# A change to a kernel

A Trainium2 kernel in raw Bass. Each change is traced through the code before it is run; then its result is given, and at the end why.

## The inputs

The reference program's inputs, by name, type and shape:

~~~text
x: float32 [2, 512, 128]
ctx_1024: float32 [2, 77, 128]
mask_Bx1xSxS2_if1: int32 [2, 1, 512, 77]
g_xattn: float32 [4]
g_ffn: float32 [4]
L0_xattn_Wq: float32 [128, 128]
L0_xattn_bq: float32 [128]
L0_xattn_Wo: float32 [128, 128]
L0_xattn_bo: float32 [128]
L0_ffn_w1: float32 [128, 512]
L0_ffn_b1: float32 [512]
L0_ffn_w2: float32 [512, 128]
L0_ffn_b2: float32 [128]
L1_xattn_Wq: float32 [128, 128]
L1_xattn_bq: float32 [128]
L1_xattn_Wk: float32 [128, 8]
L1_xattn_bk: float32 [8]
L1_xattn_Wv: float32 [128, 8]
L1_xattn_bv: float32 [8]
L1_xattn_Wo: float32 [128, 128]
L1_xattn_bo: float32 [128]
L1_ffn_gate_w: float32 [16, 128]
L1_ffn_w_gate_up: float32 [16, 128, 128]
L1_ffn_w_down: float32 [16, 64, 128]
L1_ffn_shared_w_gate: float32 [352, 128]
L1_ffn_shared_w_up: float32 [352, 128]
L1_ffn_shared_w_down: float32 [128, 352]
L1_ffn_shared_gate_w: float32 [1, 128]
L2_xattn_wq: float32 [128, 128]
L2_xattn_bq: float32 [128]
L2_xattn_wk: float32 [128, 128]
L2_xattn_bk: float32 [128]
L2_xattn_wv: float32 [128, 128]
L2_xattn_bv: float32 [128]
L2_xattn_wo: float32 [128, 128]
L2_xattn_bo: float32 [128]
L2_ffn_router_w: float32 [32, 128]
L2_ffn_router_b: float32 [32]
L2_ffn_weights1: float32 [32, 128, 32]
L2_ffn_bias1: float32 [32, 32]
L2_ffn_weights2: float32 [32, 32, 128]
L2_ffn_bias2: float32 [32, 128]
L3_xattn_Wq: float32 [128, 128]
L3_xattn_Wk: float32 [128, 128]
L3_xattn_Wv: float32 [128, 128]
L3_xattn_gru_wi: float32 [384, 128]
L3_xattn_gru_wh: float32 [384, 128]
L3_xattn_gru_bi: float32 [384]
L3_xattn_gru_bh: float32 [384]
L3_xattn_slot_norm_w: float32 [128]
L3_xattn_input_norm_w: float32 [128]
L3_ffn_rhs: float32 [128, 128]
~~~

## The kernel

This version passes the check below. Parts that the changes do not touch are left out, as marked.

~~~python
from contextlib import ExitStack
import numpy as np
import concourse.bass as bass
from concourse import mybir
ALU = mybir.AluOpType
ACT = mybir.ActivationFunctionType
AX = mybir.AxisListType
F32 = mybir.dt.float32
F32R = mybir.dt.float32r
BF16 = mybir.dt.bfloat16
I32 = mybir.dt.int32
P = 128
B = 2
S = 512
D = 128
T = S // P
# ... lines 17 to 39 left out
ROUND = 1.5 * 2.0 ** 23
# ... lines 41 to 59 left out
    at, out = 0, {}
# ... lines 61 to 83 left out
SHARED = len(SHC)
# ... lines 85 to 88 left out
        self.key, self.us, self.after = key, us, after
        self.engine, self.phase, self.half, self.args = key[0], key[1], key[2], key[3:]
        self.later, self.left, self.end = 0.0, us, None
def all_steps():
    steps = {}
    def chain(b):
        def step(phase, *args, after=(), then=None, **takes):
            previous = list(after)
            for engine, us in takes.items():
                key = engine, phase, b, *args
                steps[key] = Step(key, us, previous + (then or {}).get(engine, []))
                previous = [key]
# ... lines 101 to 107 left out
def prepare_steps(step):
    at = of(PREPARATION)
    step("keys_in", 0, pe=0.3, act=0.3, dve=1.66, pool=1.7)
    step("mask_parts", dve=0.9)
    step("masks", after=[at("dve", "mask_parts")], pe=0.87, act=0.96)
    for layer in range(3):
        before = [at("dve", "values_in", layer - 1)] if layer else [at("dve", "keys_in", 0)]
        step("values_in", layer, then={"dve": before}, pe=1.4, dve=1.25)
    for layer in (1, 2):
        step("keys_in", layer, after=[at("pe", "keys_in", layer - 1)], then={"dve": [at("dve", "keys_in", layer - 1)]},
             pe=0.3, act=0.33, dve=1.22, pool=1.7)
    step("out_bias", act=0.1)
    step("out_bias", pe=0.67)
    step("out_bias", after=[at("act", "out_bias"), at("pe", "out_bias")], dve=1.7)
    step("slots_in", 0, act=2.0, dve=2.6)
    step("slots_in", 1, after=[at("dve", "slots_in", 0)], pe=0.25, act=0.3)
    step("slots_in", 2, after=[at("act", "slots_in", 1)], pe=0.55, act=0.55)
    step("slots_in", 2, dve=1.13)
    step("slots_in", 3, after=[at("act", "slots_in", 2)], pe=2.8, act=1.0)
    step("slots_in", 3, after=[at("pe", "slots_in", 3)], dve=0.3)
    step("slots_in", 4, after=[at("dve", "slots_in", 2)], pe=0.55, act=0.45)
    step("slots_in", 4, after=[at("pe", "slots_in", 4)], dve=0.2)
def half_steps(b, step):
    at, prepared = of(b), of(PREPARATION)
    def in_order(engine, phase, *args):
        return [at(engine, phase, *args[:-1], args[-1] - 1)] if args[-1] else []
    def norm(stage, after=()):
        for h in range(2):
            step("norm", stage, h, after=list(after) + in_order("dve", "norm", stage, h),
                 then={"pool": in_order("pool", "norm", stage, h)}, dve=0.62, pool=0.9)
        if stage < 7:
# ... lines 139 to 147 stand in the diff
        step(phase, c, after=after + in_order("pe", phase, c), pe=0.9 if c else 1.12,
             **({"act": 0.5} if (phase, c) == ("down2", chunks - 1) else {}))
    def attention(stage, layer):
        bias(stage)
        turn(stage)
        step("query", layer, after=[at("act", "turn", stage)], then={"act": [prepared("act", "keys_in", 0)]},
             pe=0.86, act=0.58, dve=0.65)
        for t in range(T):
            ready = [at("act", "query", layer), prepared("dve", "keys_in", layer)]
            if not layer:
                ready.append(prepared("dve", "mask_parts"))
            step("maxima", layer, t, after=ready + in_order("pe", "maxima", layer, t),
                 then={"dve": in_order("dve", "maxima", layer, t)}, pe=0.25 if layer else 0.88, dve=1.53)
        step("max_rows", layer, after=[at("dve", "maxima", layer, T - 1)], pe=0.45, act=0.5)
        for j in range(NJ):
            ready = [at("act", "max_rows", layer), at("dve", "query", layer), prepared("pool", "keys_in", layer)]
            if not layer:
                ready.append(prepared("act", "masks"))
            step("scores", layer, j, after=ready + in_order("pe", "scores", layer, j), pe=0.95 if layer else 1.95, act=1.95)
        for j in range(NJ):
            evicted = {"act": 0.5} if j == NJ - 1 else {}
            for phase, made in (("sums", 0), ("values", layer)):
                step(phase, layer, j, after=[at("act", "scores", layer, j), prepared("dve", "values_in", made)]
                     + in_order("pe", phase, layer, j), pe=0.86, **evicted)
        step("sum_rows", layer, after=[at("act", "sums", layer, NJ - 1)], pe=0.44, dve=0.92)
        step("spread", layer, after=[at("dve", "sum_rows", layer)], then={"dve": [at("act", "values", layer, NJ - 1)]},
             pe=0.44, dve=0.6)
        step("project", stage, layer, after=[at("dve", "spread", layer)], then={"dve": [at("pool", "bias", stage)]},
             pe=0.88, dve=0.65)
        norm(stage + 1, [at("dve", "project", stage, layer)])
    norm(0)
    attention(0, 0)
    bias(1)
    turn(1)
    for m in range(C0):
        step("hidden0", m, after=[at("act", "turn", 1)] + in_order("pe", "hidden0", m), pe=0.86,
             **{"act" if m % 2 else "dve": 0.62})
        down("down0", m, C0, [at("act" if m % 2 else "dve", "hidden0", m)])
    step("back", 1, after=[at("pe", "down0", C0 - 1), at("pool", "bias", 1)], dve=0.65)
    norm(2, [at("dve", "back", 1)])
    attention(2, 1)
    turn(3)
    step("gates1", after=[at("act", "turn", 3)], pe=0.92, dve=3.0, act=0.2)
    step("weights_turn", after=[at("act", "gates1")], dve=1.97, pe=0.43, act=0.5)
    for k in range(PIECES):
        step("gate", k, after=[at("act", "turn", 3)] + in_order("pe", "gate", k),
             then={"act": in_order("act", "gate", k) + ([at("dve", "up", k - 2)] if k > 1 else [])}, pe=0.86, act=0.5)
        step("up", k, after=[at("act", "turn", 3)] + in_order("pe", "up", k),
             then={"dve": in_order("dve", "up", k) + [at("act", "gate", k)]}, pe=0.86, dve=0.6)
# ... lines 197 to 199 left out
    for c in range(C1):
        step("weigh", c, after=[at("act", "weights_turn"), prepared("act", "slots_in", 0)] + in_order("pe", "weigh", c),
             then={"dve": [at("dve", "up", SHARED + c)]}, pe=0.22, dve=0.6)
        down("down1", c, C1, [at("dve", "weigh", c)])
    step("back", 3, after=[at("pe", "down1", C1 - 1)], dve=0.65)
    norm(4, [at("dve", "back_shared"), at("dve", "back", 3)])
    attention(4, 2)
    turn(5)
    step("router", after=[at("act", "turn", 5)], pe=0.92, dve=1.74)
    step("choice_turn", after=[at("dve", "router")], pe=0.43, act=0.5, dve=0.33)
    for c in range(C2):
        step("hidden2", c, after=[at("act", "turn", 5)] + in_order("pe", "hidden2", c), pe=0.86)
# ... lines 212 to 216 left out
    norm(6, [at("dve", "back", 5)])
    step("slot_rows", after=[at("pe", "down2", C2)], pool=0.4)
    for it in range(ITERS):
        new = [at("dve", "gru_end", it - 1) if it else at("dve", "norm_end", 6, 1)]
        step("square", it, after=new, act=1.1, pool=1.2)
        step("slots_turn", it, after=new, pe=0.44, act=0.5)
        step("slot_products", it, after=[at("act", "slots_turn", it), prepared("dve", "slots_in", 3)],
             then={"dve": [at("pool", "square", it)]}, pe=0.92, dve=0.39)
        step("slot_scores", it, after=[at("dve", "slot_products", it)], then={"act": [at("pool", "slot_rows")]},
             pe=0.44, dve=0.6, act=0.6)
        for i in range(3):
            reader = "act" if i < 2 else "dve"
            step("hidden", it, i, after=[at("act", "slots_turn", it), prepared("act", "slots_in", 4)]
                 + in_order("pe", "hidden", it, i), then={"act": in_order("act", "hidden", it, i)}, pe=0.89,
                 **{reader: 0.54 if i < 2 else 0.6})
        step("slot_inverse", it, after=[at("act", "slot_scores", it), prepared("act", "slots_in", 3)], dve=0.5)
        for t in range(T):
            step("gru", it, t, after=[at("dve", "slot_inverse", it)] + in_order("pe", "gru", it, t),
# ... lines 235 to 242 stand in the diff
    step("quantised", after=[at("dve", "turn", 7), prepared("dve", "slots_in", 4)], pe=0.25, dve=1.83)
def schedule():
    steps = all_steps()
    for b, tenths in LATER.items():
# ... lines 247 to 256 left out
    banks = BankTurn()
    drained, fillers, tiled = {}, {}, "whole"
# ... lines 259 to 276 left out
        _, at, st = best
# ... lines 278 to 313 left out
        bank = self.deal([("idle", None)], drained)[0][0][1]
# ... lines 315 to 317 left out
        for name, bank in dealt:
# ... lines 319 to 323 left out
def units_of(phase, b, args):
    if phase == "keys_in":
        return [(("k", *args), "act")]
    if phase == "values_in":
        return [(("v", *args, j), "dve") for j in range(NJ)]
    if phase == "masks":
        return [(("mask_t", i), "act") for i in range(B)]
    if phase == "slots_in":
        return [[], [(("pn_t",), "act")], [(("kproj",), "act"), (("vproj",), "act")],
# ... lines 333 to 339 stand in the diff
        return [(("p", args[0], b, args[1], g), "act") for g in range(LANES)]
    if phase in OF_CHUNKS:
        return [((OF_CHUNKS[phase], args[0], b), "act")] if args[1] == 0 else []
    if phase == "hidden0":
# ... lines 344 to 354 left out
    if phase == "gru":
        return [(("u", args[0], b, args[1]), "dve")]
    one = {"query": ("q", "dve"), "max_rows": ("max_t", "act"), "sum_rows": ("sum_t", "dve"), "spread": ("inv", "dve"),
           "out_bias": ("obias", "dve"), "gates1": ("gates1", "dve"), "weights_turn": ("comb_t", "act"),
# ... lines 359 to 378 left out
class Banks:
    def __init__(self, psum, filled, drained):
        self.psum, self.filled, self.drained = psum, filled, drained
        self.bank_of, self.before, self.filled_at, self.drained_at = {}, {}, {}, {}
        for phase, b, args in ORDERS["pe"]:
# ... lines 384 to 395 left out
    def bank(self, *name):
        return self.psum[:, self.bank_of[name], :]
    def full(self, *name):
        return self.filled, self.filled_at[name]
    def emptied(self, *name):
        return self.drained_at[name]
# ... lines 402 to 405 left out
def program(nc, a, out):
    with ExitStack() as ctx:
        def sb(name, shape, dt=F32):
            return ctx.enter_context(nc.sbuf_tensor(name, shape, dt))
# ... lines 410 to 444 left out
        def half(name):
            lo, hi = halves_at[name]
            return halves[:, lo:hi]
        ident = const("ident")
# ... lines 449 to 454 stand in the diff
        mask_t = sb("mask_t", [CTX, B, S], BF16)
        gain = sb("gain", [P, 8])
        gbias = sb("gbias", [P, 4, D])
        k_t = sb("k_t", [P, 3, B, CTX])
# ... lines 459 to 483 left out
        mv = sb("mv", [P, B, T, 2])
        nw = sb("nw", [P, B, 3, T])
        xn = sb("xn", [P, B, T, D])
        xn_t = sb("xn_t", [P, B, S])
# ... lines 488 to 495 left out
        wide = sb("wide", [P, B, max(C1 + len(SHC), LANES * NJ), S])
# ... lines 497 to 505 left out
        slots = xn
        pv_t, sum_t = q_u, xn_t
        lhs_q = nothot_t
# ... lines 509 to 516 left out
        tr, tz, nn, kept = by_tile(wide[:, :, 7, :]), by_tile(wide[:, :, 8, :]), by_tile(xn_t), by_tile(q_u)
# ... lines 518 to 525 left out
        drained = {"act": sem("bank_drained_by_act"), "dve": sem("bank_drained_by_dve")}
# ... lines 527 to 529 left out
        dve_step = sem("dve_step")
        pool_step = sem("pool_step")
        act_step = sem("act_step")
# ... lines 533 to 543 left out
        def per_half(name):
            return [sem(f"{name}_{b}") for b in range(B)]
        var_ready = per_half("var_ready")
        xn_rstd_ready = per_half("xn_rstd_ready")
        xn_ready = per_half("xn_ready")
        q_hi_ready = per_half("q_hi_ready")
        rinv_ready = per_half("rinv_ready")
        bias_added = per_half("bias_added")
        gap_ready = per_half("gap_ready")
        second_ready = per_half("second_ready")
        comb_ready = per_half("comb_ready")
        hot_ready = per_half("hot_ready")
        nothot_ready = per_half("nothot_ready")
        sq_ready = per_half("sq_ready")
        rstd_ready = per_half("rstd_ready")
        nmax_ready = per_half("nmax_ready")
        vw_ready = per_half("vw_ready")
        slot_rows_ready = per_half("slot_rows_ready")
# ... lines 562 to 567 stand in the diff
        stored = sem("stored")
        banks = Banks(psum, filled, drained)
        BIASED = {0: 0, 1: 1, 2: 2, 4: 3}
        GAIN_OF = [0, 4, 1, 5, 2, 6, 3, 7]
        block = ctx.enter_context(nc.Block())
        @block.sync
        def _(sp):
# ... lines 575 to 604 left out
            for b in range(B):
                sp.wait_ge(*banks.full("out", 1, b))
# ... lines 607 to 617 left out
        def _(pool):
            G = nc.gpsimd
            steps = [0]
            def link(ins):
                steps[0] += 1
                ins.then_inc(pool_step, 1)
                pool.wait_ge(pool_step, steps[0])
            def norm(b, stage, h):
                tiles = slice(2 * h, 2 * h + 2)
                pool.wait_ge(var_ready[b], 2 * stage + h + 1)
                link(G.tensor_scalar(nw[:, b, 0, tiles], mv[:, b, tiles, 1], LN_EPS, None, ALU.add))
                G.tensor_tensor(nw[:, b, 2, tiles], nw[:, b, 0, tiles], minus_half[:, tiles], ALU.pow)\
                 .then_inc(xn_rstd_ready[b], 1)
            def bias(b, stage):
                if stage == 0:
                    pool.wait_ge(*banks.emptied("obias", PREPARATION))
                pool.wait_ge(xn_ready[b], T * (stage + 1))
                G.tensor_tensor(x[:, b, :, :], x[:, b, :, :],
                                gbias[:, BIASED[stage]:BIASED[stage] + 1, :].broadcast_to([P, T, D]),
                                ALU.add).then_inc(bias_added[b], 1)
            def keys_in(b, layer):
                pool.wait_ge(k_parts, layer + 1)
                spread_keys(G, layer, k_lo, keys_lo, keys_lo_ready)
            def slot_rows(b):
                pool.wait_ge(*banks.full("y", 5, b))
                G.memset(ex[:, b, :], RMS_EPS).then_inc(slot_rows_ready[b], 1)
            def square(b, it):
                pool.wait_ge(sq_ready[b], it + 1)
# ... lines 646 to 652 stand in the diff
            G.memset(minus_half[:, :], -0.5)
            G.memset(keys_hi[:, :, :, GK:GKP].bitcast(F32), 0.0)
            G.memset(keys_lo[:, :, :, GK:GKP].bitcast(F32), 0.0)
            G.memset(minus_max[:, GK:GKP].bitcast(F32), 0.0)
            G.memset(vproj[:, :, CTX:KEYS], 0.0)
            G.memset(ctx_4[:, :, GK:GKP], 0.0)
            G.memset(mx[:, :, :, :], 0.0).then_inc(consts_made, 1)
# ... lines 660 to 666 stand in the diff
        def _(pe):
            def start_unit(*name):
                if banks.reused(*name):
                    pe.wait_ge(*banks.free(*name))
                return banks.bank(*name)
# ... lines 672 to 679 left out
            def keys_in(b, layer):
# ... lines 681 to 685 left out
            def values_in(b, layer):
# ... lines 687 to 695 left out
            def out_bias(b):
# ... lines 697 to 703 left out
            def masks(b):
# ... lines 705 to 710 left out
            def slots_in(b, i):
# ... lines 712 to 744 left out
            def turn(b, stage):
# ... lines 746 to 748 left out
                for t in range(T):
                    pe.wait_ge(xn_ready[b], T * stage + t + 1)
                    last = nc.tensor.transpose(bk[:, t * P:(t + 1) * P], (y if stage == 7 else xn)[:, b, t, :], ident)
                last.then_inc(filled, 1)
            def query(b, layer):
                bk = start_unit("q", layer, b)
                pe.wait_ge(*banks.emptied("xn_t", 2 * layer, b))
                mm(bk, w(f"attn{layer}", "wq")[:, 0:D], xn_t[:, b, :]).then_inc(filled, 1)
# ... lines 757 to 849 left out
            def hidden0(b, m):
                bk = start_unit("h0", b, m)
                if m == 0:
                    pe.wait_ge(loaded["ffn0"], 16)
                    pe.wait_ge(*banks.emptied("xn_t", 1, b))
                mm(bk, w("ffn0", "w1")[:, m * P:(m + 1) * P], xn_t[:, b, :]).then_inc(filled, 1)
            def down0(b, m):
                add_chunk(partial(m, "out", 1, b), w("ffn0", "w2"), m, P, "h0", m, b, m == C0 - 1)
            def gates1(b):
                bk = start_unit("gates1", b)
                pe.wait_ge(loaded["ffn1"], 16)
                pe.wait_ge(*banks.emptied("xn_t", 3, b))
# ... lines 862 to 865 left out
            def first_product(name, shared_weights, weights, b, k):
                bk = start_unit(name, b, k)
                if k == 0:
                    pe.wait_ge(loaded["ffn1"], 16)
                    pe.wait_ge(*banks.emptied("xn_t", 3, b))
# ... lines 871 to 894 left out
            def router(b):
                bk = start_unit("router", b)
                pe.wait_ge(loaded["ffn2"], 16)
                pe.wait_ge(*banks.emptied("xn_t", 5, b))
# ... lines 899 to 907 left out
            def hidden2(b, c):
                bk = start_unit("h2", b, c)
                if c == 0:
                    pe.wait_ge(loaded["ffn2"], 16)
                    pe.wait_ge(*banks.emptied("xn_t", 5, b))
                mm(bk, w("ffn2", "w1")[:, c * P:(c + 1) * P], xn_t[:, b, :], stop=False)
# ... lines 914 to 923 left out
            def slots_turn(b, it):
                bk = start_unit("slots_t", it, b)
                for t in range(T):
                    if it == 0:
                        pe.wait_ge(xn_ready[b], T * 6 + t + 1)
                    elif t == 0:
                        pe.wait_ge(slots_ready[b], it)
                    last = nc.tensor.transpose(bk[:, t * P:(t + 1) * P], slots[:, b, t, :], ident)
# ... lines 932 to 954 left out
            def gru(b, it, t):
                bk = start_unit("u", it, b, t)
                if t == 0:
                    if it == 0:
                        pe.wait_ge(slot_rows_ready[b], 1)
                    pe.wait_ge(vw_ready[b], it + 1)
                mm(bk[:, 0:UPDATE], ex[0:KEYS, b, t * P:(t + 1) * P], vw_s[0:KEYS, b, :]).then_inc(filled, 1)
# ... lines 962 to 968 stand in the diff
            mine = {"keys_in": keys_in, "values_in": values_in, "out_bias": out_bias, "masks": masks, "slots_in": slots_in,
                    "turn": turn, "query": query, "maxima": maxima, "max_rows": max_rows, "scores": scores, "sums": sums, "values": values,
                    "sum_rows": sum_rows, "spread": spread, "project": project, "hidden0": hidden0, "down0": down0,
                    "gates1": gates1, "gate": gate, "up": up, "weights_turn": weights_turn,
                    "weigh": weigh, "down_shared": down_shared, "down1": down1, "router": router, "choice_turn": choice_turn, "hidden2": hidden2, "choose": choose,
                    "down2": down2, "slots_turn": slots_turn, "hidden": hidden, "slot_products": slot_products,
                    "slot_scores": slot_scores, "gru": gru, "quantised": quantised}
# ... lines 976 to 978 left out
            for phase, b, args in ORDERS["pe"]:
                if ("pe", phase, b, *args) in IDLE_FILLERS:
                    keep_warm(*IDLE_FILLERS["pe", phase, b, *args])
                mine[phase](b, *args)
        @block.scalar
        def _(act):
            A = nc.scalar
            steps = [0]
            def link(ins):
                steps[0] += 1
                ins.then_inc(act_step, 1)
                act.wait_ge(act_step, steps[0])
            def empty(dst, fn, name, rows_=P, cols_=512, **kw):
                act.wait_ge(*banks.full(*name))
                A.activation(dst, banks.bank(*name)[0:rows_, 0:cols_], fn, **kw).then_inc(drained["act"], 1)
            def keys_out(layer):
                act.wait_ge(*banks.full("k", layer))
                A.activation(k_t[:, layer, :, :].rearrange("p b k -> p (b k)"), banks.bank("k", layer)[:, 0:B * CTX],
                             ACT.Identity, bias=col(f"bk{layer}")).then_inc(drained["act"], 1)
            def round_(name, dst):
                lo, hi = rounded_at[name]
                A.activation(dst[:, :], rounded_in[:, lo:hi], ACT.Copy).then_inc(rounded_ready, 1)
            def keys_in(b, layer):
# ... lines 1002 to 1004 left out
            def masks(b):
                for i in range(B):
                    empty(mask_t[:, i, :], ACT.Copy, ("mask_t", i), CTX)
            def out_bias(b):
                act.wait_ge(loaded["rows"], 16)
                A.activation(gain[:, :], row("g"), ACT.Tanh).then_inc(gain_ready, 1)
            def slots_in(b, i):
                if i == 0:
                    act.wait_ge(loaded["rounded"], 16)
                    round_("sel1", sel1)
                    for i in range(2):
                        last = A.activation(gate_bias[:, i:i + 1], col("bi", i), ACT.Identity, bias=col("bh", i))
                    last.then_inc(gate_bias_ready, 1)
                    act.wait_ge(loaded["ctx_rows"], 16)
                    for i in range(B):
                        last = A.activation(pn[:, i, :], ctx_rows[:, i, :], ACT.Square, accum_out=p_ss[:, i:i + 1])
                    last.then_inc(p_ss_ready, 1)
                elif i == 1:
                    empty(pn_t[:, :], ACT.Copy, ("pn_t",), cols_=B * CTX, scale=col("w_in"))
                elif i == 2:
                    empty(kproj[:, :], ACT.Copy, ("kproj",), cols_=B * CTX)
                    act.wait_ge(consts_made, 1)
                    act.wait_ge(*banks.full("vproj"))
                    A.activation(vproj[:, :, 0:CTX], banks.bank("vproj")[:, 0:B * CTX].rearrange("p (b k) -> p b k", b=B),
                                 ACT.Copy).then_inc(drained["act"], 1)
                elif i == 3:
                    for i in range(B):
                        empty(vw[0:KEYS, i, 0:3 * D], ACT.Copy, ("vw", i), KEYS, 3 * D)
                else:
                    empty(rscale_b[:, :], ACT.Copy, ("rscale",), cols_=D)
                    empty(hidden_bias[:, :], ACT.Copy, ("hb",), cols_=D, scale=0.5)
# ... lines 1036 to 1041 stand in the diff
                 .then_inc(q_hi_ready[b], 1)
            def max_rows(b, layer):
                empty(mx_t[:, b, :], ACT.Copy, ("max_t", layer, b))
            def scores(b, layer, j):
                for g in range(LANES):
                    empty(wide[:, b, LANES * j + g, :], ACT.Exp, ("p", layer, b, j, g), scale=DH ** -0.5)
            def sums(b, layer, j):
                if j == NJ - 1:
                    empty(sum_t[:, b, :], ACT.Copy, ("sum", layer, b))
            def values(b, layer, j):
                empty(pv_t[:, b, :], ACT.Copy, ("pv", layer, b))
            def hidden0(b, m):
                if m % 2:
                    empty(wide[:, b, m, :], ACT.Relu, ("h0", b, m), bias=col("b1", m))
            def gates1(b):
                act.wait_ge(gap_ready[b], 1)
                A.activation(route_s[:, b, 4, :], route_s[:, b, 3, :], ACT.Exp)
                A.activation(route_s[:, b, 7, :], lg[:, b, :, E1], ACT.Tanh, scale=0.5).then_inc(second_ready[b], 1)
            def gate(b, k):
# ... lines 1061 to 1063 left out
                empty(act_s[k % 2][0:r, b, :], ACT.Silu, ("gate", b, k), r)
            def weights_turn(b):
                act.wait_ge(zeros_made, 1)
                empty(comb_t[0:2 * E1, b, :], ACT.Copy, ("comb_t", b), 2 * E1)
            def choice_turn(b):
                empty(hot_t[:, b, :], ACT.Copy, ("hot_t", b), E2)
            def choose(b, c):
                if c % 2:
                    empty(wide[:, b, c, :], ACT.Relu, ("h2", b, c), bias=col("bias1", c))
            def down2(b, c):
                empty(expert_out[:, b, :], ACT.Relu, ("y", 5, b))
            def square(b, it):
                if it == 0:
                    act.wait_ge(*banks.full("y", 5, b))
                    act.wait_ge(xn_ready[b], T * 7)
                else:
                    act.wait_ge(slots_ready[b], it)
                for t in range(T):
                    last = A.activation(sq[:, b, t, :], slots[:, b, t, :], ACT.Square, accum_out=nw[:, b, 1, t:t + 1])
                last.then_inc(sq_ready[b], 1)
            def slots_turn(b, it):
                empty(slots_t[:, b, :], ACT.Copy, ("slots_t", it, b))
            def slot_scores(b, it):
# ... lines 1087 to 1089 left out
                A.activation(ex[0:CTX, b, :], banks.bank("s", it, b)[0:CTX, :], ACT.Exp, bias=nmax[0:CTX, b, 0:1],
                             accum_out=nmax[0:CTX, b, 1:2]).then_inc(drained["act"], 1)
            def hidden(b, it, i):
                act.wait_ge(*banks.full("hidden", it, b, i))
                A.activation(gates_h[:, b, :, i * D:(i + 1) * D],
                             banks.bank("hidden", it, b, i).rearrange("p (t d) -> p t d", t=T), ACT.Copy)\
                 .then_inc(drained["act"], 1)
            def gru_r(b, it):
# ... lines 1098 to 1110 stand in the diff
                    "hidden": hidden, "gru_r": gru_r, "gru_z": gru_z, "gru_end": gru_end}
            for phase, b, args in ORDERS["act"]:
                mine[phase](b, *args)
        @block.vector
        def _(dve):
            V = nc.vector
            steps = [0]
            def link(ins):
                steps[0] += 1
                ins.then_inc(dve_step, 1)
                dve.wait_ge(dve_step, steps[0])
            def norm(b, stage, h):
# ... lines 1123 to 1125 left out
                for t in tiles:
                    last = V.bn_stats(stats[:, b, t, :], x[:, b, t, :])
                link(last)
                for t in tiles:
                    last = V.bn_aggr(mv[:, b, t, :], stats[:, b, t, :])
# ... lines 1131 to 1153 stand in the diff
                return tile.rearrange("p t d -> p (t d)")
            def add_out(b, stage):
                dve.wait_ge(*banks.full("out", stage, b))
                if stage in BIASED:
                    dve.wait_ge(bias_added[b], BIASED[stage] + 1)
                g = GAIN_OF[stage]
                V.scalar_tensor_tensor(flat(x[:, b, :, :]), banks.bank("out", stage, b), gain[:, g:g + 1],
                                       flat(x[:, b, :, :]), ALU.mult, ALU.add).then_inc(drained["dve"], 1)
                dve.wait_ge(*banks.emptied("out", stage, b))
            def keys_in(b, layer):
# ... lines 1164 to 1169 left out
                V.tensor_tensor(k_lo[:, layer, :, :], k_t[:, layer, :, :], k_hi[:, layer, :, :].bitcast(F32),
                                ALU.subtract).then_inc(k_parts, 1)
# ... lines 1172 to 1176 left out
            def mask_parts(b):
# ... lines 1178 to 1182 left out
            def out_bias(b):
# ... lines 1184 to 1189 left out
                dve.wait_ge(*banks.full("obias", PREPARATION))
                for i, stage in enumerate((0, 2, 4)):
                    g, at_ = GAIN_OF[stage], BIASED[stage]
                    last = V.scalar_tensor_tensor(gbias[:, at_, :], banks.bank("obias", PREPARATION)[:, i * D:(i + 1) * D],
                                                  gain[:, g:g + 1], gbias[:, at_, :], ALU.mult, ALU.add)
                last.then_inc(drained["dve"], 1)
            def values_in(b, layer):
# ... lines 1197 to 1201 left out
                for j in range(NJ):
                    dve.wait_ge(*banks.full("v", layer, j))
# ... lines 1204 to 1209 left out
            def slots_in(b, i):
# ... lines 1211 to 1223 left out
                elif i == 2:
# ... lines 1225 to 1229 left out
                    V.tensor_scalar(rq[:, :], rq[:, :], ROUND, 127.0, ALU.subtract, ALU.min).then_inc(rq_ready, 1)
                elif i == 3:
                    dve.wait_ge(*banks.full("kq"))
                    V.tensor_scalar(kq[:, :], banks.bank("kq")[:, 0:B * CTX], col("w_slot"), D ** -0.5, ALU.mult,
                                    ALU.mult).then_inc(drained["dve"], 1)
                elif i == 4:
                    dve.wait_ge(*banks.full("rq_t"))
                    V.tensor_scalar(rhs_q[:, :], banks.bank("rq_t")[:, 0:D], -127.0, None, ALU.max)\
                     .then_inc(drained["dve"], 1)
            def query(b, layer):
                dve.wait_ge(q_hi_ready[b], layer + 1)
                V.scalar_tensor_tensor(q_lo[:, b, :], banks.bank("q", layer, b), col(f"bq{layer}"),
                                       q_hi[:, b, :].bitcast(F32), ALU.add, ALU.subtract).then_inc(drained["dve"], 1)
            def maxima(b, layer, t):
                if layer == 0 and t == 0:
                    dve.wait_ge(consts_made, 1)
                for g in range(LANES):
                    dve.wait_ge(*banks.full("max", layer, b, t, g))
# ... lines 1248 to 1250 left out
            def sum_rows(b, layer):
                dve.wait_ge(*banks.full("sum_t", layer, b))
# ... lines 1253 to 1258 left out
            def spread(b, layer):
                dve.wait_ge(*banks.emptied("pv", layer, b))
                dve.wait_ge(*banks.full("inv", layer, b))
# ... lines 1262 to 1265 left out
            def hidden0(b, m):
                if m % 2 == 0:
                    dve.wait_ge(*banks.full("h0", b, m))
# ... lines 1269 to 1278 left out
            def gates1(b):
                rev = const("rev16").unsqueeze(1).broadcast_to([P, T, E1])
                dve.wait_ge(*banks.full("gates1", b))
# ... lines 1282 to 1291 left out
                V.tensor_tensor(gap, second, top, ALU.subtract).then_inc(gap_ready[b], 1)
# ... lines 1293 to 1307 left out
            def up(b, k):
                r, at_ = (SHC[k][1], C1 + k) if k < SHARED else (P, k - SHARED)
                dve.wait_ge(*banks.emptied("gate", b, k))
                dve.wait_ge(*banks.full("up", b, k))
                V.tensor_tensor(wide[0:r, b, at_, :], act_s[k % 2][0:r, b, :], banks.bank("up", b, k)[0:r, :], ALU.mult)\
                 .then_inc(drained["dve"], 1)
            def weigh(b, c):
                dve.wait_ge(*banks.emptied("up", b, SHARED + c))
                dve.wait_ge(*banks.full("e_w", b, c))
# ... lines 1317 to 1326 left out
            def back_shared(b):
                dve.wait_ge(*banks.full("s_out", b))
# ... lines 1329 to 1333 left out
            def router(b):
                rev = const("rev32").unsqueeze(1).broadcast_to([P, T, E2])
                dve.wait_ge(*banks.full("router", b))
                V.tensor_tensor(lg[:, b, :, :], banks.bank("router", b)[:, 0:T * E2].rearrange("p (t e) -> p t e", t=T),
                                row("router_b").unsqueeze(1).broadcast_to([P, T, E2]), ALU.add)\
# ... lines 1339 to 1342 left out
            def choice_turn(b):
                dve.wait_ge(zeros_made, 1)
                dve.wait_ge(*banks.emptied("hot_t", b))
                V.tensor_scalar(nothot_t[0:E2, b, :], hot_t[:, b, :], 1.0, -MASKED, ALU.subtract, ALU.mult)\
                 .then_inc(nothot_ready[b], 1)
            def choose(b, c):
                if c % 2 == 0:
                    dve.wait_ge(*banks.full("h2", b, c))
                    V.tensor_scalar(wide[:, b, c, :], banks.bank("h2", b, c), col("bias1", c), 0.0, ALU.add, ALU.max)\
                     .then_inc(drained["dve"], 1)
            def slot_products(b, it):
                dve.wait_ge(*banks.full("st", it, b))
                dve.wait_ge(rstd_ready[b], it + 1)
                V.tensor_tensor(products[:, b, :, :],
                                banks.bank("st", it, b)[:, 0:T * CTX].rearrange("p (t k) -> p t k", t=T),
                                nw[:, b, 2, :].unsqueeze(2).broadcast_to([P, T, CTX]), ALU.mult).then_inc(drained["dve"], 1)
            def slot_scores(b, it):
                dve.wait_ge(*banks.full("s", it, b))
                V.tensor_reduce(nmax[0:CTX, b, 0:1], banks.bank("s", it, b)[0:CTX, :], AX.X, ALU.max, negate=True)\
                 .then_inc(nmax_ready[b], 1)
            def hidden(b, it, i):
                if it == 0:
                    dve.wait_ge(*banks.emptied("hb"))
                dve.wait_ge(*banks.full("hidden", it, b, i))
                V.scalar_tensor_tensor(gates_h[:, b, :, 2 * D:3 * D],
                                       banks.bank("hidden", it, b, i).rearrange("p (t d) -> p t d", t=T), 0.5,
                                       hidden_bias[:, :].unsqueeze(1).broadcast_to([P, T, D]), ALU.mult, ALU.add)\
                 .then_inc(drained["dve"], 1)
            def slot_inverse(b, it):
# ... lines 1372 to 1377 left out
            def gru(b, it, t):
                u = banks.bank("u", it, b, t)
                inverse = route_s[:, b, 1, t:t + 1]
# ... lines 1381 to 1383 left out
                dve.wait_ge(*banks.full("u", it, b, t))
                link(V.reciprocal(inverse, u[:, 3 * D:3 * D + 1]))
                V.scalar_tensor_tensor(gates[:, b, t, :], u[:, 0:3 * D], inverse, gates_h[:, b, t, :], ALU.mult, ALU.add)\
                 .then_inc(drained["dve"], 1)
            def gru_r(b, it):
                dve.wait_ge(r_ready[b], it + 1)
# ... lines 1390 to 1400 stand in the diff
            def slots_back(b):
                dve.wait_ge(slots_ready[b], ITERS)
                g = GAIN_OF[6]
# ... lines 1404 to 1413 stand in the diff
                dve.wait_ge(*banks.full("out", 7, b))
                for t in range(T):
                    last = V.scalar_tensor_tensor(xn[:, b, t, :], banks.bank("out", 7, b)[:, t * P:(t + 1) * P],
                                                  route_s[:, b, 3, t:t + 1], rscale_b[:, :], ALU.mult, ALU.mult)
                last.then_inc(drained["dve"], 1)
# ... lines 1419 to 1431 stand in the diff
            for phase, b, args in ORDERS["dve"]:
                mine[phase](b, *args)
def _constants():
    part = np.arange(P)
# ... lines 1436 to 1457 left out
def _side_by_side(m, n=P):
    k = -(-m.shape[0] // n)
    full = np.zeros((k * n,) + m.shape[1:], m.dtype)
    full[:m.shape[0]] = m
    return full.reshape(k, n, -1).transpose(1, 0, 2).reshape(n, -1)
def _layout(i):
# ... lines 1464 to 1466 left out
    def grouped(m, rest=0.0):
        m = filled(m, GROUPS * VALUES).reshape(m.shape[:-1] + (GROUPS, VALUES))
        m = np.concatenate([m, np.full(m.shape[:-1] + (2 * G3,), rest, m.dtype)], -1)
# ... lines 1470 to 1511 left out
~~~

## The check

Each version is built for the chip and then run in the instruction-level simulator with its race detector on. The run must end, and the outputs must be finite and agree with the reference within bounds. A version can fail by a data race, a semaphore race, a deadlock, NaN or inf, wrong values, a read of memory that it has not written, or a refusal by the build. The simulator fills memory that was never written with NaN and refuses most reads of bytes that still belong to an earlier tile. The race detector takes semaphore waits and drains, with what follows from them, as order. Queue order serves between TensorE's matmuls and transposes, except in the row-tile case below; on another engine it does not order a compute instruction's write after an earlier compute instruction's read, whatever the distance. It also counts as data races, when nothing orders them, two engines on one PSUM bank and 32-partition quadrant, reads included; two matmuls from different row tiles of one tiling mode into one bank and quadrant; and two Pool instructions in which different Q7 cores both read or both write the same 16 partitions, the cores being counted from each operand's start partition. A wait on an engine's compute instruction covers its earlier compute instructions. Most reads of SBUF or PSUM bytes last written under another tensor's name are refused, padding included.

## Change 1, to the kernel above

~~~diff
--- before.py
+++ after.py
@@ -139,9 +139,13 @@
             for h in range(2):
                 step("norm_end", stage, h, after=[at("pool", "norm", stage, h)] + in_order("dve", "norm_end", stage, h), dve=0.51)
         else:
-            step("norm_end", stage, 1, after=[at("pool", "norm", stage, 1)], dve=3.87)
+            step("norm_end", stage, 1, after=[at("pool", "norm", stage, 1)], dve=0.1)
+            step("scaled", after=[at("dve", "norm_end", stage, 1)], act=1.0, dve=2.1)
     def turn(stage):
-        step("turn", stage, after=[at("dve", "norm_end", stage, 1)], pe=0.44, **{"act" if stage < 7 else "dve": 0.55})
+        if stage < 7:
+            step("turn", stage, after=[at("dve", "norm_end", stage, 1)], pe=0.44, act=0.55)
+        else:
+            step("turn", stage, after=[at("dve", "scaled")], pe=0.44, act=0.55, dve=0.25)
     def bias(stage):
         step("bias", stage, after=[at("dve", "norm_end", stage, 1), prepared("dve", "out_bias")], pool=1.2)
     def down(phase, c, chunks, after):
@@ -235,8 +239,8 @@
                  then={"dve": [at("act", "hidden", it, 1), at("dve", "hidden", it, 2)] + in_order("dve", "gru", it, t)},
                  pe=0.65, dve=0.69)
         step("gru_r", it, after=[at("dve", "gru", it, T - 1)], act=0.53, dve=1.3)
-        step("gru_z", it, after=[at("dve", "gru", it, T - 1)], act=1.23, dve=0.6)
-        step("gru_end", it, after=[at("dve", "gru_r", it)], then={"dve": [at("dve", "gru_z", it)]}, act=0.53, dve=1.3)
+        step("gru_z", it, after=[at("dve", "gru", it, T - 1)], act=1.23, pool=1.27)
+        step("gru_end", it, after=[at("dve", "gru_r", it)], then={"dve": [at("pool", "gru_z", it)]}, act=0.53, dve=1.3)
     step("slots_back", after=[at("dve", "gru_end", ITERS - 1)], dve=0.65)
     norm(7, [at("dve", "slots_back")])
     turn(7)
@@ -333,7 +337,7 @@
                 [(("kq",), "dve"), (("vw", 0), "act"), (("vw", 1), "act")],
                 [(("rq_t",), "dve"), (("rscale",), "act"), (("hb",), "act")]][args[0]]
     if phase == "turn":
-        return [(("xn_t", args[0], b), "dve" if args[0] == 7 else "act")]
+        return [(("xn_t", args[0], b), "act")]
     if phase == "maxima":
         return [(("max", args[0], b, args[1], g), "dve") for g in range(LANES)]
     if phase == "scores":
@@ -449,6 +453,7 @@
         ident16, sel2 = half("ident16"), half("sel2")
         key_of = half("key_of")[0:CTX, :]
         half_col = sb("half_col", [P, 1])
+        round_col = sb("round_col", [P, 1])
         zeros16 = sb("zeros16", [P, P], BF16)
         sel1 = sb("sel1", [P, C1 * P], F32R)
         mask_b16 = sb("mask_b16", [P, B, T, CTX], BF16)
@@ -562,6 +567,10 @@
         r_ready = per_half("r_ready")
         n_in_ready = per_half("n_in_ready")
         z_ready = per_half("z_ready")
+        kept_ready = per_half("kept_ready")
+        centre_ready = per_half("centre_ready")
+        scaled_ready = per_half("scaled_ready")
+        lhs_ready = per_half("lhs_ready")
         n_ready = per_half("n_ready")
         slots_ready = per_half("slots_ready")
         x_final = per_half("x_final")
@@ -646,7 +655,11 @@
                 link(G.tensor_scalar(nw[:, b, 0, :], nw[:, b, 1, :], 1.0 / D, RMS_EPS, ALU.mult, ALU.add))
                 G.tensor_tensor(nw[:, b, 2, :], nw[:, b, 0, :], minus_half[:, :], ALU.pow)\
                  .then_inc(rstd_ready[b], 1)
+            def gru_z(b, it):
+                pool.wait_ge(z_ready[b], it + 1)
+                G.tensor_tensor(kept[:, b, :, :], tz[:, b, :, :], slots[:, b, :, :], ALU.mult).then_inc(kept_ready[b], 1)
             G.memset(half_col[:, :], 0.5)
+            G.memset(round_col[:, :], -ROUND)
             G.memset(zeros16[:, :], 0.0)
             G.memset(nmax[:, :, 2:3], 1.0)
             G.memset(vw[:, :, 3 * D:UPDATE], 1.0)
@@ -660,7 +673,7 @@
             G.memset(comb_t[:, :, :].bitcast(F32), 0.0)
             G.memset(nothot_t[:, :, :], 0.0).then_inc(zeros_made, 1)
             pool.wait_ge(consts_made, 1)
-            mine = {"norm": norm, "bias": bias, "keys_in": keys_in, "square": square, "slot_rows": slot_rows}
+            mine = {"norm": norm, "bias": bias, "keys_in": keys_in, "square": square, "slot_rows": slot_rows, "gru_z": gru_z}
             for phase, b, args in ORDERS["pool"]:
                 mine[phase](b, *args)
         @block.tensor
@@ -962,7 +975,7 @@
             def quantised(b):
                 bk = start_unit("out", 7, b)
                 pe.wait_ge(*banks.emptied("rq_t"))
-                pe.wait_ge(*banks.emptied("xn_t", 7, b))
+                pe.wait_ge(lhs_ready[b], 1)
                 for t in range(T):
                     last = mm(bk[:, t * P:(t + 1) * P], lhs_q[:, b, t * P:(t + 1) * P], rhs_q[:, :])
                 last.then_inc(filled, 1)
@@ -1036,6 +1049,14 @@
             def turn(b, stage):
                 if stage < 7:
                     empty(xn_t[:, b, :], ACT.Copy, ("xn_t", stage, b))
+                else:
+                    empty(lhs_q[:, b, :], ACT.Identity, ("xn_t", 7, b), bias=round_col[:, :])
+            def scaled(b):
+                act.wait_ge(centre_ready[b], 1)
+                for t in range(T):
+                    last = A.activation(xn[:, b, t, :], x[:, b, t, :], ACT.Identity, bias=nw[:, b, 0, t:t + 1],
+                                        scale=nw[:, b, 2, t:t + 1])
+                last.then_inc(scaled_ready[b], 1)
             def query(b, layer):
                 act.wait_ge(*banks.full("q", layer, b))
                 A.activation(q_hi[:, b, :], banks.bank("q", layer, b), ACT.Identity, bias=col(f"bq{layer}"))\
@@ -1098,13 +1119,14 @@
                 act.wait_ge(*banks.emptied("u", it, b, T - 1))
                 A.activation(tr[:, b, :, :], gates[:, b, :, 0:D], ACT.Tanh, scale=0.5).then_inc(r_ready[b], 1)
             def gru_z(b, it):
+                act.wait_ge(*banks.emptied("u", it, b, T - 1))
                 link(A.activation(tz[:, b, :, :], gates[:, b, :, D:2 * D], ACT.Tanh, scale=0.5))
                 A.activation(tz[:, b, :, :], tz[:, b, :, :], ACT.Identity, bias=half_col[:, :], scale=0.5)\
                  .then_inc(z_ready[b], 1)
             def gru_end(b, it):
                 act.wait_ge(n_in_ready[b], it + 1)
                 A.activation(nn[:, b, :, :], tr[:, b, :, :], ACT.Tanh).then_inc(n_ready[b], 1)
-            mine = {"keys_in": keys_in, "masks": masks, "out_bias": out_bias, "slots_in": slots_in, "turn": turn,
+            mine = {"keys_in": keys_in, "masks": masks, "out_bias": out_bias, "slots_in": slots_in, "turn": turn, "scaled": scaled,
                     "query": query, "max_rows": max_rows, "scores": scores, "sums": sums, "values": values,
                     "hidden0": hidden0, "gates1": gates1, "gate": gate, "weights_turn": weights_turn, "choice_turn": choice_turn,
                     "choose": choose, "down2": down2, "square": square, "slots_turn": slots_turn, "slot_scores": slot_scores,
@@ -1131,23 +1153,22 @@
                 last.then_inc(var_ready[b], 1)
             def norm_end(b, stage, h):
                 dve.wait_ge(xn_rstd_ready[b], 2 * stage + h + 1)
-                for t in range(2 * h, 2 * h + 2) if stage < 7 else range(T):
-                    last = V.tensor_scalar(xn[:, b, t, :], x[:, b, t, :], mv[:, b, t, 0:1], nw[:, b, 2, t:t + 1],
-                                           ALU.subtract, ALU.mult)
-                    if stage < 7:
-                        last.then_inc(xn_ready[b], 1)
-                if stage < 7:
+                if stage == 7:
+                    V.scalar_tensor_tensor(nw[:, b, 0, :], mv[:, b, :, 0], -1.0, nw[:, b, 2, :], ALU.mult, ALU.mult)\
+                     .then_inc(centre_ready[b], 1)
                     return
-                link(last)
+                for t in range(2 * h, 2 * h + 2):
+                    V.tensor_scalar(xn[:, b, t, :], x[:, b, t, :], mv[:, b, t, 0:1], nw[:, b, 2, t:t + 1],
+                                    ALU.subtract, ALU.mult).then_inc(xn_ready[b], 1)
+            def scaled(b):
+                dve.wait_ge(scaled_ready[b], 1)
                 amax, scale, inverse = (route_s[:, b, i, :] for i in (2, 3, 4))
                 link(V.tensor_reduce(amax, xn[:, b, :, :], AX.X, ALU.max, apply_absolute_value=True))
                 link(V.tensor_scalar(scale, amax, 1e-12, 1.0 / 127.0, ALU.max, ALU.mult))
                 link(V.reciprocal(inverse, scale))
                 for t in range(T):
-                    last = V.tensor_scalar(y[:, b, t, :], xn[:, b, t, :], inverse[:, t:t + 1], ROUND, ALU.mult, ALU.add)
-                link(last)
-                V.tensor_scalar(y[:, b, :, :], y[:, b, :, :], ROUND, 127.0, ALU.subtract, ALU.min)\
-                 .then_inc(xn_ready[b], T)
+                    V.tensor_scalar(y[:, b, t, :], xn[:, b, t, :], inverse[:, t:t + 1], ROUND, ALU.mult, ALU.add)\
+                     .then_inc(xn_ready[b], 1)
             def lane_heads(g):
                 return slice(g * LANE, (g + 1) * LANE, DH)
             def flat(tile):
@@ -1390,11 +1411,10 @@
                 link(V.tensor_tensor(tr[:, b, :, :], tr[:, b, :, :], gates_h[:, b, :, 2 * D:3 * D], ALU.mult))
                 V.tensor_tensor(tr[:, b, :, :], tr[:, b, :, :], gates[:, b, :, 2 * D:3 * D], ALU.add)\
                  .then_inc(n_in_ready[b], 1)
-            def gru_z(b, it):
-                dve.wait_ge(z_ready[b], it + 1)
-                V.tensor_tensor(kept[:, b, :, :], tz[:, b, :, :], slots[:, b, :, :], ALU.mult)
             def gru_end(b, it):
                 dve.wait_ge(n_ready[b], it + 1)
+                dve.wait_ge(kept_ready[b], it + 1)
+                dve.wait_ge(z_ready[b], it + 1)
                 link(V.scalar_tensor_tensor(nn[:, b, :, :], tz[:, b, :, :], 1.0, nn[:, b, :, :], ALU.subtract, ALU.mult))
                 V.tensor_tensor(slots[:, b, :, :], kept[:, b, :, :], nn[:, b, :, :], ALU.subtract)\
                  .then_inc(slots_ready[b], 1)
@@ -1404,10 +1424,8 @@
                 link(V.scalar_tensor_tensor(flat(x[:, b, :, :]), flat(slots[:, b, :, :]), gain[:, g:g + 1],
                                             flat(x[:, b, :, :]), ALU.mult, ALU.add))
             def turn(b, stage):
-                if stage == 7:
-                    dve.wait_ge(*banks.full("xn_t", 7, b))
-                    V.tensor_scalar(lhs_q[:, b, :], banks.bank("xn_t", 7, b), -127.0, None, ALU.max)\
-                     .then_inc(drained["dve"], 1)
+                dve.wait_ge(*banks.emptied("xn_t", 7, b))
+                V.tensor_scalar(lhs_q[:, b, :], lhs_q[:, b, :], -127.0, 127.0, ALU.max, ALU.min).then_inc(lhs_ready[b], 1)
             def quantised(b):
                 g = GAIN_OF[7]
                 dve.wait_ge(*banks.emptied("rscale"))
@@ -1419,13 +1437,13 @@
                 dve.wait_ge(*banks.emptied("out", 7, b))
                 V.scalar_tensor_tensor(flat(x[:, b, :, :]), flat(xn[:, b, :, :]), gain[:, g:g + 1],
                                        flat(x[:, b, :, :]), ALU.mult, ALU.add).then_inc(x_final[b], 1)
-            mine = {"norm": norm, "norm_end": norm_end, "keys_in": keys_in, "mask_parts": mask_parts, "values_in": values_in,
+            mine = {"norm": norm, "norm_end": norm_end, "scaled": scaled, "keys_in": keys_in, "mask_parts": mask_parts, "values_in": values_in,
                     "out_bias": out_bias, "slots_in": slots_in, "query": query, "maxima": maxima, "sum_rows": sum_rows, "spread": spread,
                     "project": project,
                     "hidden0": hidden0, "back": back, "gates1": gates1, "weights_turn": weights_turn,
                     "back_shared": back_shared, "up": up, "weigh": weigh, "router": router, "choice_turn": choice_turn,
                     "choose": choose, "slot_products": slot_products, "slot_scores": slot_scores, "hidden": hidden,
-                    "slot_inverse": slot_inverse, "gru": gru, "gru_r": gru_r, "gru_z": gru_z, "gru_end": gru_end,
+                    "slot_inverse": slot_inverse, "gru": gru, "gru_r": gru_r, "gru_end": gru_end,
                     "slots_back": slots_back,
                     "turn": turn, "quantised": quantised}
             V.memset(idle_t, 0.0).then_inc(idle_made, 1)
~~~

### Trace

1. Hunks in order.
 - `norm(7)`: `norm_end` shortened; new step `scaled` (ACT, then DVE); `turn` 7 becomes PE, ACT, DVE.
 - GRU steps: `gru_z` becomes ACT then Pool; DVE `gru_end` depends on Pool `gru_z`.
 - `units_of`: unit `("xn_t", 7, b)` now has reader `act`.
 - New buffer `round_col` [P,1]; new per-half semaphores `kept_ready`, `centre_ready`, `scaled_ready`, `lhs_ready`.
 - Pool: `gru_z` writes `kept`; memset of `round_col`; dispatch entry.
 - PE `quantised`: waits on `lhs_ready`.
 - ACT: `turn` 7 writes `lhs_q`; `scaled` writes `xn`; `gru_z` gets a wait on the last `u`.
 - DVE: `norm_end` 7 writes `nw[:, b, 0, :]`; `scaled` writes `y`; `gru_z` removed; `gru_end` gets two waits; `turn` clamps `lhs_q`.

2. Does each new wait have a step edge, so that the engine orders cannot cross?
 ACT `scaled` waits on `centre_ready`, with edge `at("dve", "norm_end", stage, 1)`. DVE `scaled` follows ACT in the chain. PE `turn` 7 follows `at("dve", "scaled")`. PE `quantised` follows `at("dve", "turn", 7)`. Pool `gru_z` follows ACT `gru_z`, which follows the last DVE `gru`. DVE `gru_end` has ACT `gru_end` by chain and Pool `gru_z` by `then`; that Pool edge also implies `z_ready`. The list-building code is left out, but every printed wait has an edge. All phase names are in the matching `mine` dictionaries, and DVE no longer gets `gru_z`.

3. `norm_end` 7, counts. Pool adds 1 to `xn_rstd_ready[b]` per norm half: 2 × 8 = 16. The wait is 2·7 + 1 + 1 = 16, the last increment. Does the overwrite of `nw[:, b, 0, :]` hit a Pool reader? The Pool `ALU.pow` instruction that reads slot 0 is the one carrying the increment, and the wait covers the earlier half, so the overwrite is ordered.
 `mv` was written by DVE `bn_aggr`. Pool waited on `var_ready` for it and DVE waits on Pool, so this same-engine read is ordered through semaphores. Shapes: `mv[:, b, :, 0]` is [P,T] with step 2, `nw` slots are [P,T]. The result is −mean·rstd.

4. ACT `scaled`. It reads `x`, `nw` slot 0 and slot 2, and writes `xn`. `x` was last written in `slots_back` under `link`; slot 0 carries `centre_ready`; slot 2 comes from Pool through DVE's wait.
 Question: do old readers of `xn` (also `slots`) remain? The ACT `square` reads went through `sq_ready`, Pool, `rstd_ready` and DVE `slot_products`; PE's slot transposes preceded the `u` products DVE waited on; Pool's `kept` product is covered by `kept_ready`; `slots_back`'s read is linked. All lie before `centre_ready`. Scale and bias are [P,1] pointers, which the Trainium skill's ScalarE page allows as an affine before the function, so x·rstd − mean·rstd equals the old (x − mean)·rstd up to rounding.

5. DVE `scaled`. The wait is 1, and the single increment rides on the last of four ACT writes, which covers the earlier three. `amax`, `scale`, `inverse` are linked in turn. Then four `y` writes each add 1 to `xn_ready[b]`.
 Run: seven stages gave 28; PE waits T·7 + t + 1, namely 29, 30, 31, 32, and the four writes supply exactly these from one engine in order. Before the change one increment of T reached 32 too. ACT `square` at `it == 0` still waits for 28.

6. Values of `y`. They now keep the added ROUND: 12582912 + n, with |n| about 127, exactly representable in fp32. Is the transpose exact? It runs in transpose mode, and the PSUM page states that transposes write the input dtype uncast. The printed lines do not show `y`'s dtype, though the old code stored the same rounded sum in `y` between its two passes, which only worked if these integers survived there.
 ACT then computes fma(v, 1, −ROUND) = n. `round_col` is −12582912, exact. Small integers fit `lhs_q` in bf16 or fp32. DVE clamps at −127 and 127, the same pair of limits as before.

7. `round_col` visibility. Pool sets it before the `mx` memset that increments `consts_made`. ACT waits for `consts_made` in `slots_in` 2, and `slots_in` 3 (needed by `slot_inverse`) follows it, so it precedes `turn` 7. The name and shape are its own; 4 bytes per partition.

8. `lhs_q` is `nothot_t`. Pool zeroed it, DVE wrote it in `choice_turn`, PE read it in the router stage. ACT's write follows `banks.full("xn_t", 7, b)`, a much later PE increment, and those transposes waited on later DVE work. DVE's in-place clamp waits on `emptied("xn_t", 7, b)`; PE waits on `lhs_ready[b]` 1, incremented by that clamp. Same tensor name throughout.
 The unit's drain is now counted on ACT, matching the `drained["act"]` increment inside `empty`. The counting lines are left out, but both sides name `act`. DVE no longer touches that bank.

9. Pool `gru_z`, iteration 0. ACT waits for the last `u`, writes `tz` twice (linked), increments `z_ready`. Pool waits for 1, reads `tz` and `slots`, writes `kept`. `slots` is written by DVE before the `u` drain, so it is visible. Earlier users of `q_u`: attention's evictions and DVE's reads precede the PE fills that DVE waited on, and that knowledge reaches Pool through ACT.
 Iteration 1 and last: could ACT's new `tz` overtake readers? ACT waits on `u(it, T-1)`, a DVE instruction after DVE `gru_end(it-1)`, which had waited on `kept_ready` = it. So Pool's read is finished. DVE's own reads of `tz` and `kept` in `gru_end(it-1)` also precede that drain.
 Pool overwriting `kept` is ordered the same way. All operands start at partition 0, so each Q7 core stays on its own partitions; all are SBUF.

10. Waits lost with DVE `gru_z`: only `z_ready`, restored in `gru_end`. It still protects `gates[..., D:2D]`, which ACT reads and DVE's next `gru` overwrites. DVE's write to `slots` in `gru_end` follows `kept_ready[b]` = it + 1, closing the overwrite against Pool's read. At the end `quantised` rewrites `xn` after `banks.full("out", 7, b)`, which follows PE's `lhs_ready` wait and hence all `y` reads; its write to `x` follows `scaled_ready`.

11. Resources. Eight more semaphores; the visible per-half lists come to roughly sixty, though some are unseen. Total SBUF cannot be formed; growth is one column.

12. No fault was reached. The riskiest new access is Pool's read of `slots` and `tz` beside DVE's rewrite, closed by `dve.wait_ge(kept_ready[b], it + 1)`. What remains is rounding flips from the fused affine, at most one quantisation step on rare elements, and the unseen dtype of `y`. The forecast is that the version passes.

Verdict before the run: it passes the check (chance of passing: 87 in 100).

### Result

The version passed the check.

## Why change 1 passed

A near version failed with a data race:

~~~text
RaceCondition: Single-core race (core 0)
WRITE(wide) without proper synchronization with prior op READ(wide) which is Activation instruction #187, but this WRITE is only synchronized with Activation instructions through #185.
Prior Instruction I-3119 : ACT Activation out=[dt.float32@wide_set+4096:[[12288, 128], [1, 512]]] in=[dt.float32@wide_set+4736:[[12288, 128], [384, 4], [1, 128]], 0, 0.5, 0] func=ActivationFunctionType.Tanh  update:S[act_step]++1
[cut]
~~~

From that version to this one:

~~~diff
--- before.py
+++ after.py
@@ -1120,4 +1120,5 @@
                 A.activation(tr[:, b, :, :], gates[:, b, :, 0:D], ACT.Tanh, scale=0.5).then_inc(r_ready[b], 1)
             def gru_z(b, it):
+                act.wait_ge(*banks.emptied("u", it, b, T - 1))
                 link(A.activation(tz[:, b, :, :], gates[:, b, :, D:2 * D], ACT.Tanh, scale=0.5))
                 A.activation(tz[:, b, :, :], tz[:, b, :, :], ACT.Identity, bias=half_col[:, :], scale=0.5)\
~~~

The easiest place to break is ACT's `gru_z`, which reads `gates[:, b, :, D:2 * D]`. The steps `gru_r` and `gru_z` have the same edge, `at("dve", "gru", it, T - 1)`, and no edge joins them, so the printed steps let ACT's queue put either first. The line that holds is `act.wait_ge(*banks.emptied("u", it, b, T - 1))` inside `gru_z` itself. It waits for DVE's last `gru` write, and a wait covers that engine's earlier instructions.

The near version lacks only this line. Its message names the Tanh with scale 0.5 and `S[act_step]++1`, reading steps `[384, 4]`: the linked Tanh of `gru_z`, instruction #187. The WRITE was ordered only through #185. DVE's `gru_end` waits on `z_ready`, so anything after it would cover #187. That leaves, as the likely writer, the same iteration's DVE `gru` into `gates`: ACT read before the data was there. The message does not print the writer.

The rule comes from the check: semaphore waits make order. The earlier passing kernel also had no wait there. Probably its ACT order put `gru_r`, which waits on the same `u`, first; the order-building lines are left out.

On a chip. No chip run of this version is shown, and a pass in the simulator leaves that open.

The trace in hindsight. The forecast was right, but the deciding risk was closed only in passing. Step 9's "ACT waits for the last `u`" names the right wait, then uses it for Pool's access to `slots` and `kept` and against overtaking readers of `tz`; `gru_z` ahead of `gru_r`, reading `gates` early, was not asked. Step 12 names `kept_ready` as the closing line; the near version had that line and still raced.

Step 11 is false in "roughly sixty": 16 + 6 + 4 = 26 printed per-half names, times 2, give 52.

Steps 3 (16), 5 (29 to 32) and 7 recount correctly. Steps 2, 6, 8 and 11 rest partly on left-out lines: the order builder, `y`'s dtype, the bank counting, the unseen semaphores. The pass settles these doubts for the simulator, including the rounding doubt of step 12.

To carry over. When a change alters step costs or edges in a generated engine order, check that each instruction waits for its own producer, rather than relying on a wait in a sibling step that no edge keeps ahead of it.
